# A change to a kernel

A Trainium2 kernel in Tile. Each change is traced through the code before it is run; then its result is given, and at the end why.

## The inputs

The reference program's inputs, by name, type and shape:

~~~text
x: float32 [4, 32, 128, 128]
L0_conv_norm1_w: float32 [1]
L0_conv_norm1_b: float32 [1]
L0_conv_Kcw: float32 [1, 32, 32, 17, 2]
L0_conv_Ksw: float32 [32, 1]
L0_conv_Qcw: float32 [1, 32, 32, 17, 2]
L0_conv_Qsw: float32 [32, 1]
L0_conv_Vcw: float32 [1, 32, 32, 17, 2]
L0_conv_Vsw: float32 [32, 1]
L0_conv_Pcw: float32 [32, 1, 64, 33, 2]
L0_conv_Psw: float32 [1, 32]
L0_conv_attn_w: float32 [1]
L0_conv_attn_b: float32 [1]
L0_conv_norm2_w: float32 [1]
L0_conv_norm2_b: float32 [1]
L0_conv_m0cw: float32 [1, 1, 64, 33, 2]
L0_conv_m0sw: float32 [1, 1]
L0_conv_m1cw: float32 [1, 1, 64, 33, 2]
L0_conv_m1sw: float32 [1, 1]
L0_conv_mon_w: float32 [1]
L0_conv_mon_b: float32 [1]
L1_attn_W1: float32 [256, 16]
L1_attn_b1: float32 [16]
L1_attn_w2: float32 [16, 1]
L1_attn_b2: float32 [1]
L1_ffn_router_w: float32 [128, 8]
L1_ffn_router_b: float32 [8]
L1_ffn_expert_w: float32 [8, 128, 128]
L1_ffn_expert_b: float32 [8, 128]
~~~

## The kernel

This version passes the check below. Parts that the changes do not touch are left out, as marked.

~~~python
import numpy as np
import concourse.bass as bass
import concourse.tile as tile
from concourse import mybir
from concourse.masks import make_identity
F32 = mybir.dt.float32
AF = mybir.ActivationFunctionType
ALU = mybir.AluOpType
AX = mybir.AxisListType
PSUM = bass.MemoryType.PSUM
P = 128
B, T, H, C = 4, 32, 128, 128
NH = 32
KX, KY = 64, 33
KA = 17
KP = 9
GI = 8
# ... lines 18 to 21 left out
NE = 8
IC = 1024
NB = IC // P
QC = 512
QB = QC // P
(N1W, N1B, AW, AB, N2W, N2B, MW, MB, S0, S1, B2) = range(11)
B1, W2, RB = 11, 27, 43
NSMALL = 51
def _constants():
# ... lines 31 to 46 left out
    same = (p[:, None] % 32 == np.arange(32)[None, :]).astype(np.float64)
# ... lines 48 to 53 left out
    pairs = np.concatenate([np.tile(eye, (4, 1)), np.concatenate([eye, eye, -eye, -eye])], 1)
# ... lines 55 to 86 left out
    twice_low = np.where((p == 0) | (p == KY + 1), 2.0, 1.0)
    last_row = np.where(p % 4 == 3, 2.0, 1.0)
# ... lines 89 to 110 left out
def _inv_std(nc, small, out, var, eps, nhalf):
    n = out.shape[1]
    ve = small.tile([P, n], F32, name="ve", tag=f"ve{n}")
# ... lines 114 to 117 left out
):
    nc = tc.nc
    pools = [tc.tile_pool(name="l0_const", bufs=1), tc.tile_pool(name="l0_ps", bufs=2, space=PSUM)]
    pools.append(tc.tile_pool(name="l0_x", bufs=2))
    right = [
        tc.tile_pool(name="l0_gb", bufs=1, side="right"),
        tc.tile_pool(name="l0_modes", bufs=1, side="right"),
    ]
    const, ps, images, values, modes = (p.__enter__() for p in pools + right)
    def behind(later, earlier):
        tc.add_manual_dep(
            later.ins,
            earlier.ins.name,
            mybir.DependencyInfo(mybir.DependencyClass.NoSync, mybir.DependencyReason.DATA),
            reason="order",
        )
    def load(b, earlier=None):
# ... lines 135 to 146 left out
    loaded = load(0)
# ... lines 148 to 151 left out
    at = [0]
# ... lines 153 to 160 left out
    same, block = columns(32), columns(4)
# ... lines 162 to 167 left out
    twice_low, last_row, half_zero = (columns(1) for _ in range(3))
    par = const.tile([P, NSMALL], F32, name="par")
    nc.sync.dma_start(out=par, in_=small_row.partition_broadcast(P))
    ident = const.tile([P, P], F32, name="ident")
# ... lines 172 to 190 left out
    work = [
        tc.tile_pool(name="l0_grp", bufs=2),
        tc.tile_pool(name="l0_small", bufs=1),
    ]
    grp, small = (p.__enter__() for p in work)
    pools += work
    flip = [0]
    def evacuate(out, in_, sign=1.0):
        flip[0] = (flip[0] + 1) % 3
        if flip[0]:
            nc.scalar.activation(out, in_, AF.Copy, scale=sign)
        else:
            nc.vector.tensor_scalar(out, in_, sign, None, ALU.mult)
    def per_image(name):
        return small.tile([P, T], F32, name=name, tag=name)
    def scalars(op, name, a, b):
        out = per_image(name)
        if isinstance(b, float) or b.shape[1] == 1:
            nc.vector.tensor_scalar(out, a, b, None, op)
        else:
            nc.vector.tensor_tensor(out, a, b, op)
        return out
    roots = {}
    def inv_std(name, var, n=T):
        ve, r = (one(f"{name}{k}", n) for k in ("_ve", ""))
        t = small.tile([P, n], F32, name=f"{name}_t", tag=f"inv_t{n}")
        nc.vector.tensor_scalar(ve, var, 1e-5, None, ALU.add)
        log = nc.scalar.activation(r, ve, AF.Ln)
        if name == "gn_r" and "gelu" in roots:
            behind(log, roots["gelu"])
        roots[name] = nc.scalar.activation(r, r, AF.Exp, scale=-0.5)
        nc.vector.tensor_mul(t, r, r)
        nc.vector.tensor_mul(t, t, ve)
        nc.vector.tensor_scalar(t, t, -0.5, 1.5, ALU.mult, ALU.add)
        nc.vector.tensor_mul(r, r, t)
        return r, ve
    def stats(name, st, tag="wide"):
# ... lines 228 to 236 left out
        m = ps.tile([P, 2, T], F32, name="m", tag=tag)
# ... lines 238 to 244 left out
        x0 = ps.tile([P, 2, T], F32, name="x0", tag="wide")
        nc.tensor.matmul(x0[:, 0], rows, pk[:, 0], start=True, stop=True)
        for r, part in ((0, rows[:, 64:]), (64, rows[:, :64])):
            nc.tensor.matmul(x0[r : r + 64, 1], part, pk[:, 0], start=True, stop=True)
        flat = small.tile([P, 2, T], F32, name="flat", tag="flat")
        nc.vector.tensor_copy(flat, x0)
        return mean, var, flat
    def half_rows(images, z, last):
        for k in range(0, GI, 4):
            pz = ps.tile([P, 4, 2, KX], F32, name="pz", tag="a")
# ... lines 255 to 262 left out
            nc.scalar.copy(z[:, k : k + 4], pz[:, :, :, :32])
            nc.scalar.copy(last[:, :, k : k + 4], pz[:, :, :, 32].rearrange("p t r -> p r t"))
        return mm
    def four_rows(images, z, k, copy, at=None):
        pz = ps.tile([P, 4, P], F32, name="pz", tag="a")
        for j in range(4):
            nc.tensor.matmul(pz[:, j], images[(k if at is None else at) + j], rows, start=True, stop=True)
        return copy(z[:, k : k + 4], pz)
    def first_step(images, z):
        for k in range(0, GI, 4):
            four_rows(images, z, k, evacuate)
    def inverse(spec, take):
        for k in range(0, GI, 4):
            pv2 = ps.tile([2 * KY, 4, P], F32, name="pv2", tag="a")
# ... lines 277 to 283 stand in the diff
            take(k, four)
    GROUPS = range(0, T, GI)
    HALVES = range(2)
    def image(a, g, slot):
        return 16 * a + 8 * (slot // 2) + 2 * g + slot % 2
    def row_products(spec, a, ahead=(), slots=range(4), wide=None):
        wide = wide or [ps.tile([P, 2, 512], F32, name="y1", tag="wide") for _ in range(2)]
        for slot in slots:
# ... lines 292 to 304 left out
        roots["rows"] = mm
        return wide
    def four_images(wide, g, copy, v_ring=dict(tag="v", bufs=3), tag="b"):
        v = grp.tile([P, 4, C], F32, name="v1", **v_ring)
        copied = copy(v.rearrange("p k c -> p (k c)"), wide[g // 2][:, g % 2])
        four = ps.tile([P, 4, C], F32, name="four", tag=tag)
        return four, nc.tensor.matmul(four, inv, v, start=True, stop=True), copied
    def back(spec, a, take, begun=(), copy=None, apart=False):
        wide, *ready = begun or [row_products(spec, a)]
        for g in range(4):
            four, inverted, roots["v"] = (
                ready[g]
                if g < len(ready)
                else four_images(
                    wide,
                    g,
                    copy or evacuate,
# ... lines 322 to 328 left out
    def sums(name, matrix, src, tag="wide"):
        m = ps.tile(list(src.shape), F32, name=name, tag=tag)
        summing[name] = nc.tensor.matmul(m, matrix, src, start=True, stop=True)
        return m
    def one(name, n=1):
        return small.tile([P, n], F32, name=name, tag=name)
    def image_squares(xt, earlier=None):
        parts = []
        for g in GROUPS:
            xx2 = grp.tile([P, GI, C], F32, name="xx2", tag="pr", bufs=6)
            square = nc.scalar.activation(xx2, xt[:, g : g + GI], AF.Square)
            if earlier is not None:
                behind(square, earlier)
            parts.append(xx2)
# ... lines 343 to 349 stand in the diff
                for k, src in enumerate((xt[:, 4 * m : 4 * m + 4], xx2[:, 4 * h : 4 * h + 4])):
                    r = 64 * k + 32 * (m % 2)
                    mm = nc.tensor.matmul(
                        rows8[r : r + 32],
                        one_of_8[:, 7 - m : 39 - m],
                        src,
                        start=m < 2,
                        stop=m > 5,
                    )
                    products.append(mm)
        ev = grp.tile([P, 4, C], F32, name="ev", tag="pr", bufs=6)
        copied = nc.scalar.copy(ev, rows8)
        if earlier is not None:
# ... lines 363 to 369 stand in the diff
                nc.tensor.matmul(s12[k][:, j::4], ev[r, j], one_row[r], start=True, stop=True)
        sv = small.tile([P, 2, T], F32, name="sv", tag="sv")
        for k in range(2):
            nc.vector.tensor_copy(sv[:, k], s12[k])
        return sv
    def group_moments(sv, earlier=None):
        tot = one("tot", 2)
        nc.vector.tensor_reduce(tot, sv, AX.X, ALU.add)
        mg = sums("mg", group, tot)
        if earlier is not None:
            behind(summing["mg"], earlier)
        gm = one("gm")
        nc.vector.tensor_copy(gm, mg[:, 0:1])
        gv = one("gv")
        nc.vector.tensor_mul(gv, gm, gm)
        nc.vector.tensor_tensor(gv, mg[:, 1:2], gv, ALU.subtract)
        shift = one("shift")
        nc.vector.tensor_scalar(shift, gm, -128.0, None, ALU.mult)
        return sv, gm, gv, shift
    def image_scales(sv, gm, gv, shift):
        gr, _ = inv_std("gn_r", gv, 1)
        gs = one("gs")
        nc.vector.tensor_mul(gs, gm, gr)
        colg = small.tile([P, NX], F32, name="colg", tag="colg")
        nc.vector.tensor_scalar(colg, cols, gr, None, ALU.mult)
        gs128 = one("gs128")
        nc.vector.tensor_scalar(gs128, gs, 128.0, None, ALU.mult)
        gg = one("gg")
        nc.vector.tensor_mul(gg, gs, gs128)
        gr2 = one("gr2")
        nc.vector.tensor_mul(gr2, gr, gr)
        grs = one("grs")
        nc.vector.tensor_scalar(grs, gs, gr, -2.0, ALU.mult, ALU.mult)
        nc.vector.tensor_scalar(sv[:, 1], sv[:, 1], gr2, gg, ALU.mult, ALU.add)
        nc.vector.scalar_tensor_tensor(sv[:, 1], sv[:, 0], grs, sv[:, 1], ALU.mult, ALU.add)
        nc.vector.tensor_scalar(sv[:, 0], sv[:, 0], gr, gs128, ALU.mult, ALU.subtract)
        sv_op = nc.vector.tensor_scalar(sv, sv, 1.0 / NPIX, None, ALU.mult)
        both = small.tile([P, 2, 32], F32, name="both", tag="both")
        nc.vector.tensor_scalar(both[:, 0], of_group, gr, None, ALU.mult)
        nc.vector.tensor_scalar(both[:, 1], of_group, gs, -1.0, ALU.mult, ALU.mult)
        return both, colg, shift, sv, sv_op
    def image_weights(sv, earlier):
        my = sums("my", ones, sv, "a")
        behind(summing["my"], earlier)
        ym, yv = per_image("ym"), per_image("yv")
# ... lines 415 to 424 stand in the diff
        both, colg, shift, sv, _ = normed
        by_group = small.tile([P, 2, 32], F32, name="by_group", tag="by_group")
# ... lines 427 to 440 stand in the diff
            it = ps.tile([P, GI // 2, NX], F32, name="it", tag="b")
            for j in range(GI // 2):
                mm = nc.tensor.matmul(
                    it[:, j], z[:, 2 * j : 2 * j + 2].rearrange("p t r x -> p (t r x)"), colg, start=True, stop=True
                )
                if g == GI and then is not None:
                    behind(mm, summing["ms"])
            k = g % half // 2
            roots["fold"] = nc.scalar.copy(folded[g // half][:, k : k + GI // 2], it[:, :, : 2 * n])
        def unfold(a):
            fold = folded[a]
            t = slice(half * a, half * a + half)
            scale = ysc[:, t].rearrange("p (k i) -> p i k", i=2)
            em = ps.tile([P, 2, 512], F32, name="em", tag="wide")
            em = em[:, :, : 2 * pairs * KP].rearrange("p i (m k y) -> p i m k y", m=2, y=KP)
            for m, w in enumerate((slice(32, 96), slice(0, 64))):
                for k, (trig, c0) in enumerate(((of_cos, n), (of_sin, 0))):
                    for e in range(2):
                        for i in range(2):
                            r = slice(64 * i, 64 * i + 64)
                            nc.tensor.matmul(
                                em[64 * e : 64 * e + 64, i, m],
                                trig[r, w],
                                fold[r, :, c0 + e : c0 + e + 2 * KP : 2],
# ... lines 465 to 467 left out
            std = ps.tile([P, 2, 512], F32, name="std", tag="wide")
            std = std[:, :, : pairs * n].rearrange("p i (k y) -> p i k y", y=n)
            for i in range(2):
                r = slice(64 * i, 64 * i + 64)
                nc.tensor.matmul(std[:, i], of_cos[r, 96:], fold[r, :, n:], start=True, stop=False)
            for i in range(2):
                r = slice(64 * i, 64 * i + 64)
                nc.tensor.matmul(std[:, i, :, :KY], of_sin[r, 96:], fold[r, :, :KY], start=False, stop=True)
            for m, dst in enumerate((xe, xm)):
                nc.vector.tensor_tensor(
                    dst[:, :, t].rearrange("p y (k i) -> p i k y", i=2),
                    em[:, :, m],
                    scale.unsqueeze(3).to_broadcast([P, 2, pairs, KP]),
                    ALU.mult,
                )
            bias = par[:1, N1B : N1B + 1].to_broadcast([1, half])
            nc.vector.tensor_copy(xe[:1, 0, t], bias)
            nc.vector.tensor_copy(xm[32:33, 0, t], par[32:33, N1B : N1B + 1].to_broadcast([1, half]))
            if a == 0:
                nc.scalar.copy(xe[:, :, T:], xe[:, :, t])
            nc.vector.tensor_tensor(
                xx[:, t].rearrange("p (k i) y -> p i k y", i=2),
                std,
                scale.unsqueeze(3).to_broadcast([P, 2, pairs, n]),
                ALU.mult,
# ... lines 493 to 501 stand in the diff
                    nc.sync.dma_start(
                        out=dst[t, part, 32 - x0 : KX - x0].rearrange("t x y -> x t y"),
                        in_=src[KX * part + x0 : KX * part + x0 + 32, :, :KY],
                    )
        def edge_row():
            m = 2 * n - 1
            o32 = ps.tile([m, T], F32, name="o32", tag="a")
            nc.tensor.matmul(o32, colg[:, n:], z32[:, 0], start=True, stop=False)
            nc.tensor.matmul(o32, colg[:, :m], z32[:, 1], start=False, stop=True)
# ... lines 511 to 538 stand in the diff
                nc.scalar.copy(by_group, groups)
            if g == GI and then is not None:
                then(made)
            nc.scalar.activation(z[:, :, 0, 0], z[:, :, 0, 0], AF.Identity, bias=shift)
            if waiting:
                columns_of(*waiting.pop())
            if g == 3 * GI:
                unfold(0)
            waiting.append((g, z))
# ... lines 548 to 557 stand in the diff
        for ri, op in enumerate((ALU.add, ALU.subtract)):
# ... lines 559 to 565 stand in the diff
        of_row = []
        for ri, (b, d, op) in enumerate(
            ((v_re, v_im, ALU.subtract), (v_im, v_re, ALU.add))
        ):
            g = grp.tile([P, KX // 4, KY], F32, name=f"g{ri}", tag="fold")
            behind(nc.scalar.activation(g, pw[:, :, :, ri], AF.Identity, scale=hv[:, 2:3]), roots["fold"])
# ... lines 572 to 575 left out
            of_row.append(g.rearrange("p x y -> p (x y)"))
        return of_row
    def spread_values(picked, scored, softmax, inverted):
        n = KX * KY // 8
        for q in range(4):
            for k in range(2):
                rows_of = picked[:, k, q].rearrange("p s n -> p (s n)")
                for ri in range(2):
                    to = ps.tile([P, 2, 512], F32, name="gw", tag="wide")[:, :, :n]
                    for h in range(2):
                        mm = nc.tensor.matmul(
                            to[:, h], rows_of, of_row[ri][:, n * h : n * h + n], start=True, stop=True
                        )
                        behind(mm, scored)
                    part = gb[:, k, ri, 2 * n * q : 2 * n * q + 2 * n].rearrange("p (h m) -> p h m", h=2)
                    if ri and (q or k):
                        behind(nc.vector.tensor_copy(part, to), inverted)
                    else:
                        copied = nc.scalar.copy(part, to)
                        if q or k:
                            behind(copied, softmax)
    def steps(a, *dims):
        return bass.AP(tensor=a.tensor, offset=a.offset, ap=[a.ap[0], *dims])
    def attention_weights(b, front, hooks=None):
        xx, (xe, xm), _, (x32, w32), *_ = front
        half = T // 2
        nd = half + 1
        xp = ps.tile([P, KP, T + half], F32, name="xp", tag="wide")
        copied = nc.scalar.copy(xp, xe)
        masked = 2 * KP
        hm = modes.tile([P, T, masked], F32, name=f"hm_{b}", tag="hm")
        ahead = hooks[4](copied) if hooks else None
        copied = nc.scalar.activation(hm[:, :, 1:], xx[:, :, 1:masked], AF.Identity, scale=high)
        if ahead is not None:
            behind(copied, ahead)
        nc.scalar.activation(hm[:, :, 0], xx[:, :, 0], AF.Identity, scale=half_high)
        tt = [P, T, nd]
        so = ps.tile([P, 2, T], F32, name="so", tag="b")
        xs, xh = per_image("xs"), per_image("xh")
        nc.scalar.copy(xs, xx[:, :, KY])
        copied = nc.scalar.activation(xh, xx[:, :, KY], AF.Copy, scale=0.5)
# ... lines 617 to 679 left out
        mx = small.tile([2 * NH, half], F32, name="mx", tag="mx")
        nc.vector.tensor_reduce(mx, sc, AX.X, ALU.max)
        less = grp.tile(nn, F32, name="less", tag="v", bufs=3)
        nc.vector.tensor_tensor(less, sc, mx.unsqueeze(2).to_broadcast(nn), ALU.subtract)
        copy = hooks[3](scored) if hooks else None
        ex = grp.tile([2 * NH, half, 2, T], F32, name="ex", tag="pr", bufs=6)
        softmax = nc.scalar.activation(ex, less.unsqueeze(2).to_broadcast([2 * NH, half, 2, T]), AF.Exp)
        if hooks:
            behind(softmax, copy)
        sm = small.tile([2 * NH, half], F32, name="sm", tag="mx")
        nc.vector.tensor_reduce(sm, ex[:, :, 0], AX.X, ALU.add)
        inverted = nc.vector.reciprocal(sm, sm)
        ph = grp.tile([2 * NH, T, half], F32, name="ph", tag="pr", bufs=6)
        for h in range(2):
            r = slice(32 * h, 32 * h + 32)
            first = ex.rearrange("n t r d -> n (t r d)")[r, T - half * h :]
            product = nc.gpsimd.tensor_tensor(
                ph[r],
                steps(first, [1, T], [2 * T - 1, half]),
                sm[r].unsqueeze(1).to_broadcast([32, T, half]),
                ALU.mult,
            )
            if ahead is not None:
# ... lines 703 to 705 left out
        prd = dram.tile([2, T, 16, T], F32, name=f"prd_{b}")
        pr = big.tile([P, 4, 2, T], F32, name=f"pr_{b}", tag="prob")
        for k in range(2):
            for h in range(2):
                p0 = 32 * h + 16 * k
                nc.sync.dma_start(
                    out=prd[k, :, :, 16 * h : 16 * h + 16].rearrange("s n t -> n s t"),
                    in_=ph[p0 : p0 + 16],
                )
            read = nc.sync.dma_start(
# ... lines 716 to 722 stand in the diff
        by_four = small.tile([P, 2, 4, 4], F32, name="by_four", tag="cp")
        for h in range(2):
            r = slice(32 * h, 32 * h + 32)
            cm = ps.tile([P, 4], F32, name="cm", tag="a")
            for t in range(16):
                j = 32 * (t % 4)
                mm = nc.tensor.matmul(
                    cm[j : j + 32, t // 4 : t // 4 + 1], ph[r, :, t], pv[r], start=True, stop=True
                )
                if earlier is not None:
                    behind(mm, earlier)
            nc.vector.tensor_tensor(
                by_four[:, h],
                block.unsqueeze(1).to_broadcast([P, 4, 4]),
                cm.unsqueeze(2).to_broadcast([P, 4, 4]),
                ALU.mult,
            )
        cp = ps.tile([P, 2, T], F32, name="cp", tag="a")
        nc.tensor.matmul(cp[:, 0], alike, by_four.rearrange("p h k j -> p (h k j)"), start=True, stop=True)
        nc.vector.scalar_tensor_tensor(cp[:, 1], cp[:, 0], own, same, ALU.mult, ALU.add)
        bd = small.tile([P, 4, T], F32, name="bd", tag="bd")
        nc.vector.tensor_tensor(
            bd,
            block.unsqueeze(2).to_broadcast([P, 4, T]),
            cp[:, 1].unsqueeze(1).to_broadcast([P, 4, T]),
            ALU.mult,
        )
        by_part = small.tile([P, 2, T], F32, name="by_part", tag="by_part")
        nc.vector.tensor_tensor(
            by_part,
            turn_of.unsqueeze(2).to_broadcast([P, 2, T]),
# ... lines 754 to 759 stand in the diff
    kq_rev = prep.tile([KX, 2, NH, 2], F32, name="kq_rev")
    nc.sync.dma_start(out=kq_rev, in_=kq_mirror)
    kq = [(kq_raw[:, n], kq_rev[:, n]) for n in range(2)]
    skip = prep.tile([P, 2, NH], F32, name="skip")
    nc.sync.dma_start(out=skip, in_=heads_row[: 2 * NH].partition_broadcast(P))
    hv = prep.tile([P, 4], F32, name="hv")
    nc.sync.dma_start(out=hv, in_=heads_by_row)
    v_raw = prep.tile([P, KX // 4, KA, 2], F32, name="v_raw")
    nc.sync.dma_start(out=v_raw, in_=v_modes.rearrange("n (q x) y r -> (n q) x y r", q=4))
# ... lines 769 to 774 left out
    normed = image_scales(*group_moments(image_moments(image_rows(loaded, image_squares(loaded))[0])))
    front = spectra_of_images(0, loaded, normed)
    shape = [P, KP, NH]
    parts = []
    for n in range(2):
        raw, rev = kq[n]
        for ri, op in enumerate((ALU.add, ALU.subtract)):
            c0 = raw[:KX, 0, :, ri]
            behind(nc.vector.tensor_tensor(c0, c0, rev[:, :, ri], op), normed[4])
            nc.vector.tensor_scalar(c0, c0, 0.5, None, ALU.mult)
        re = raw[:, :, :, 0]
        by_head = skip[:, n].unsqueeze(1).to_broadcast(shape)
        behind(nc.vector.tensor_tensor(re, re, by_head, ALU.add), normed[4])
        parts.append((re, raw[:, :, :, 1]))
    (k_re, k_im), (q_re, q_im) = parts
    for dst, a, c, op in (
        (w_re, q_re, q_im, ALU.add),
        (w_im, q_im, q_re, ALU.subtract),
    ):
        t = prep.tile(shape, F32, name="wt", tag="wt")
        nc.vector.scalar_tensor_tensor(dst, a, 128.0, k_re, ALU.mult, ALU.mult)
# ... lines 796 to 801 stand in the diff
    qkd = prep.tile([NH, NH], F32, name="qkd")
    nc.vector.tensor_scalar(qkd, ident[:NH, :NH], qk1, None, ALU.mult)
    pq = ps.tile([P, NH], F32, name="pq", tag="a")
    nc.tensor.matmul(pq, ones[:NH], qkd, start=True, stop=True)
    nc.vector.tensor_copy(qk, pq)
    nc.vector.tensor_mul(pv, hs[:, 2:3], hs[:, 3:4])
    prep_pool.__exit__(None, None, None)
    pools.append(tc.tile_pool(name="l0_big", bufs=1))
    right.append(tc.tile_pool(name="l0_xb", bufs=4, side="right"))
    big, late = (p.__enter__() for p in (pools[-1], right[-1]))
    weights = attention_weights(0, front)
    picked = grp.tile([P, 2, 4, 8, 16], F32, name="picked", tag="z")
    for k in range(2):
# ... lines 815 to 821 stand in the diff
    first_rev = const.tile([P, 3], F32, name="first_rev")
    nc.sync.dma_start(out=first_rev, in_=first_mirror)
    mask_columns = const.tile([P, 1, 4], F32, name="mask_columns")
    nc.sync.dma_start(out=mask_columns, in_=mcols)
    mask_rows = const.tile([P, 1, 2, KX], F32, name="mask_rows")
    nc.sync.dma_start(out=mask_rows, in_=mrows)
    def mode_tables(earlier):
        c0 = first_table[:, 0]
        for part, op in ((slice(0, 1), ALU.add), (slice(1, 3), ALU.subtract)):
            behind(nc.vector.tensor_tensor(c0[:, part], c0[:, part], first_rev[:, part], op), earlier)
        nc.vector.tensor_scalar(c0, c0, 0.5, None, ALU.mult)
# ... lines 833 to 836 left out
        for n in range(1):
# ... lines 838 to 848 left out
            c0 = const.tile([P, 4], F32, name=f"column{n}")
            behind(nc.vector.tensor_scalar(c0[:, :2], col, 1.0 / 256, None, ALU.mult), earlier)
            nc.vector.tensor_scalar(c0[:64, 1:2], c0[:64, 1:2], -1.0, None, ALU.mult)
# ... lines 852 to 855 left out
            nc.vector.tensor_copy(c0[:, 3:4], h[:, 0:1])
            nc.vector.tensor_mul(h, h, h)
            nc.vector.tensor_tensor(c0[:, 2:3], h[:, 0:1], h[:, 1:2], ALU.add)
# ... lines 859 to 861 left out
            for r in (0, 64):
                nc.vector.tensor_copy(c0[r + 32 : r + 33, 2:3], h[r + 32 : r + 33, 0:1])
                nc.vector.memset(c0[r : r + 1, 2:4], 0.0)
            layers.append((w[:, 0], turned, (en, c0[:, 2:3]), (sq, c0[:, 3:4]), c0))
    for b in range(B):
        xt = loaded
        by_group = front[5]
        xd = front[2]
        pr = weights[0]
        q = big.tile([P, T, C], F32, name=f"q_{b}", tag="q")
        mixed = [inverted] if b else []
        def product(*args, **kw):
# ... lines 874 to 876 left out
            mixed.append(mm)
        def turn(c0):
            px = ps.tile([P, 4, P], F32, name="pxt", tag="b")
            for k in range(4):
                for j in range(4):
                    product(
                        px[32 * j : 32 * j + 32, k], xt[:, :, c0 + 4 * k + j], ident, start=True, stop=True
                    )
            xq = grp.tile([P, 4, P], F32, name="xq", tag="v", bufs=3)
            for k in range(4):
                g = c0 // 4 + k
                nc.scalar.activation(
# ... lines 889 to 891 left out
                    bias=by_group[:, 1, g : g + 1],
                    scale=by_group[:, 0, g : g + 1],
                )
            return c0, xq
        def skip(c0, xq):
            sk = ps.tile([P, 16, T], F32, name="sk", tag="b")
            for k in range(4):
                product(sk[:, 4 * k : 4 * k + 4], xq[:, k], bd, start=True, stop=True)
            nc.scalar.copy(q[:, :, c0 : c0 + 16], sk.rearrange("w c t -> w t c"))
        rs = big.tile([P, KX, KY], F32, name=f"rs_{b}", tag="rs")
        xy = big.tile([P, 2, KX * KY], F32, name=f"xy_{b}", tag="y")
# ... lines 903 to 909 stand in the diff
        ]
        turned, at_c = None, 0
        for x0 in range(0, KX, NK):
            nk = min(NK, KX - x0)
            m = nk * KY
            po = ps.tile([P, NK * KY], F32, name="po", tag="a")[:, :m]
            for i in range(4):
                xb = late.tile([P, 2, NK * KY], F32, name="xb", tag="xb")[:, :, :m]
                for r in range(2):
                    broadcast = nc.sync.dma_start(
                        out=xb[:, r],
                        in_=xd[8 * i : 8 * i + 8, r, 1 + x0 : 1 + x0 + nk]
                        .rearrange("s x y -> s (x y)")
                        .unsqueeze(1)
                        .to_broadcast([8, 16, m]),
                    )
                    if x0 and i == 0:
                        behind(broadcast, weights[3])
                if x0 and by_images:
                    to, of = by_images.pop(0)
                    nc.sync.dma_start(out=to, in_=of)
                xw = ps.tile([P, 2, 512], F32, name="xw", tag="wide")[:, :, :m]
                for r in range(2):
                    c = nc.scalar.copy(xw[:, r], xb[:, r])
                    if x0 == 0:
                        behind(c, roots["v"] if b else weights[4])
                for k in range(2):
                    us = []
                    for ri in range(2):
                        u = grp.tile([P, 2, NK * KY], F32, name="u", tag="pr", bufs=6)[:, :, :m]
                        gk = gb[:, k, ri, x0 * KY : x0 * KY + m].unsqueeze(1).to_broadcast([P, 2, m])
                        if ri == 0 and (k == 0 or i == 1 or i == 3 and x0 // NK % 2 == 0):
                            weighed = nc.gpsimd.tensor_tensor(u, xb, gk, ALU.mult)
                            if "added" in roots:
                                behind(weighed, roots["added"])
                        else:
                            weighed_last = nc.vector.tensor_tensor(u, xw, gk, ALU.mult)
                        us.append(u)
# ... lines 948 to 968 left out
        if b + 1 < B:
            loaded = load(b + 1, broadcast)
# ... lines 971 to 977 left out
        def rows_of(y0):
            n = min(8, KY - y0)
            py = ps.tile([P, 8, 2, T], F32, name="py", tag="ba"[y0 // 8 % 2])
# ... lines 981 to 991 left out
            copied = nc.scalar.copy(yf[:, :, :, y0 : y0 + n].rearrange("p t r y -> p y r t"), pys[y0])
# ... lines 993 to 1029 left out
        def flat_part(flat):
            c0 = layers[0][4]
# ... lines 1032 to 1038 left out
        if b + 1 < B:
            next_squares = image_squares(loaded, roots["rows_copied"])
# ... lines 1041 to 1050 left out
        qr, _ = inv_std("q_r", qv)
# ... lines 1052 to 1054 left out
        r2, _ = inv_std("r2", va)
# ... lines 1056 to 1058 left out
        def add_attention(g, earlier=None):
            for t in range(g, g + GI):
                added = nc.vector.scalar_tensor_tensor(
                    xr[:, t], q[:, t], ra[:, t : t + 1], xr[:, t], ALU.mult, ALU.add
                )
                if earlier is not None:
                    behind(added, earlier)
        def negative(spec, slots):
            return nc.scalar.activation(spec[:, slots, :64], spec[:, slots, P:], AF.Copy, scale=-1.0)
        def energy(s, sq, by_row, slots, earlier=None):
# ... lines 1069 to 1079 left out
        def spectra(src, ready=(), weights=(), earlier=None):
# ... lines 1081 to 1084 left out
            for a in HALVES:
# ... lines 1086 to 1109 left out
                nc.vector.tensor_tensor(
                    one_, px, by_re.unsqueeze(1).unsqueeze(1).to_broadcast(shape), ALU.mult
                )
                nc.vector.tensor_tensor(
                    two, px[:, :, ::-1], by_im.unsqueeze(1).to_broadcast(shape), ALU.mult
# ... lines 1115 to 1122 left out
        def weighed(name, sq, squares, weights, tag, s=None, earlier=None):
            by_row, by_column = weights
            if s is None:
                s = small.tile([P, GI], F32, name=f"{name}_r", tag="weighed")
                energy(s, sq, by_row, slice(0, GI))
            by_t = per_image(f"{name}_s")
            spread = [P, 4, 4, 2]
            nc.vector.tensor_tensor(
                by_t.rearrange("p (k g i) -> p k g i", g=4, i=2),
                block.unsqueeze(1).unsqueeze(3).to_broadcast(spread),
                s.rearrange("p (k i) -> p k i", i=2).unsqueeze(2).to_broadcast(spread),
# ... lines 1134 to 1137 left out
            if earlier is not None:
# ... lines 1139 to 1144 left out
        r0, ve = inv_std("r0", v0)
        hq = scalars(ALU.mult, "hq", ve, r0)
        nc.vector.tensor_scalar(hq, hq, par[:, S0 : S0 + 1], None, ALU.mult)
        hs0 = scalars(ALU.mult, "hs0", r0, r2)
        hb = scalars(ALU.mult, "hb", r2, qm)
        nc.vector.tensor_scalar(hb, hb, -1.0, par[:, N2B : N2B + 1], ALU.mult, ALU.add)
        nc.vector.tensor_scalar(hb, hb, par[:, S0 : S0 + 1], None, ALU.mult)
        gl = big.tile([P, T, C], F32, name=f"g_{b}", tag="y")
        st = grp.tile([P, T, 6], F32, name="st", tag="st")
        acts, fours, wide = [], {}, {}
        def in_order(act):
            if acts:
# ... lines 1157 to 1163 stand in the diff
                    pv2[:, j],
                    modes_of_q[:, 4 * k + j].rearrange("p r y -> p (r y)"),
                    inv,
                    start=True,
# ... lines 1168 to 1174 stand in the diff
            for j in range(4):
                mm = nc.tensor.matmul(fours[k][:, j], v[:, j], icol, start=True, stop=True)
            return mm
        def gelu(k):
            for j in range(4):
                t = 4 * k + j
# ... lines 1181 to 1183 left out
                roots["gelu"] = in_order(
# ... lines 1185 to 1190 left out
                    )
                )
                nc.vector.bn_stats(st[:, t], gl[:, t])
        def early_rows(k):
            h, k = divmod(4 * k, GI)
            if k == 0:
# ... lines 1197 to 1215 stand in the diff
            gelu(k)
            early_rows(k - 4)
        if b + 1 < B:
            summed = group_moments(sv, inverted)
        for g in GROUPS[2:]:
            add_attention(g, roots["gelu"])
        logarithms()
        if b + 1 == B:
            first((ps, images))
# ... lines 1225 to 1228 left out
        if b + 1 < B:
            normed = image_scales(*summed)
        sums_of = [small.tile([P, GI], F32, name=n, tag=n) for n in ("v1_r", "vc_r")]
        spec, sq = spectra(
# ... lines 1233 to 1235 left out
            normed[4] if b + 1 < B else None,
        )
        made = {}
        def coefficients(product=None):
            for t, w in zip(sums_of, layers[0][2:4]):
                energy(t, sq, w[0], slice(4, GI))
            tag = "a" if product is None else "wide"
            v1 = weighed("v1", sq, squares, layers[0][2], tag, sums_of[0], product)
            vc = weighed("vc", sq, squares, layers[0][3], tag, sums_of[1], product)
            r1, _ = inv_std("r1", v1)
            s1 = par[:, S1 : S1 + 1]
# ... lines 1247 to 1253 left out
            rm, _ = inv_std("rm", v1)
            nc.vector.tensor_scalar(rm, rm, par[:, MW : MW + 1], None, ALU.mult)
# ... lines 1256 to 1260 left out
            nc.vector.tensor_scalar(cq, cq, -1.0, par[:, AB : AB + 1], ALU.mult, ALU.add)
            nc.vector.tensor_scalar(cq, cq, par[:, MB : MB + 1], None, ALU.add)
# ... lines 1263 to 1265 left out
        if b + 1 < B:
            front = spectra_of_images(b + 1, loaded, normed, coefficients)
# ... lines 1268 to 1293 left out
        if b + 1 < B:
# ... lines 1295 to 1315 left out
            def third_quarter(scores, copied):
                for t in range(late_ones, T):
                    act = scale(t)
                    behind(act, copied)
                ready.append(act)
                begun.append(row_products(spec, 0, (scores,), range(2)))
                return add_scaled(images_of[2])
            def begin(scored):
                row_products(spec, 0, (scored,), range(2, 4), begun[0])
                begun.append(four_images(begun[0], 0, nc.scalar.copy))
                behind(begun[1][2], ready[0])
                return begun[1][2]
            def rest(softmax, product):
                roots["added"] = add_scaled(images_of[3])
                behind(roots["added"], product)
            weights = attention_weights(b + 1, front, (first_half, third_quarter, rest, begin, first_ones, factored))
# ... lines 1332 to 1336 left out
        for a in HALVES:
            groups = [slice(16 * a + g, 16 * a + g + GI) for g in (0, GI)]
            def last(images, four):
                g = images[0] - 16 * a
                to = xr[:, 16 * a : 16 * a + 16].rearrange("p (k t) c -> p k t c", k=2)[:, :, g : g + 2]
                added = nc.vector.tensor_tensor(to, to, four.rearrange("p (k t) c -> p k t c", k=2), ALU.add)
                if a == 0:
                    behind(added, weights[7])
# ... lines 1345 to 1355 left out
            if b + 1 < B:
                if a:
                    begun = [row_products(spec, a)]
                    rows_last = roots["rows"]
                inverted = back(spec, a, last, begun, nc.scalar.copy)
# ... lines 1361 to 1367 stand in the diff
                    behind(stored, weights[3])
    for p in reversed(pools):
        p.__exit__(None, None, None)
def layer1(tc, x1, w1t_in, signs, vec17, expert_w, expert_b, router_w, small_row, out):
    nc = tc.nc
    nblk = T
    before, images = yield
    first_pool = tc.tile_pool(name="l1_first", bufs=1, side="right")
    first = first_pool.__enter__()
    spare = images.tile([P, T, C], F32, name="spare", tag="x")
    pools, banks = [], []
    def misc(name):
        if not pools:
            return before.tile([P, 512], F32, name=name, tag="wide")
        banks.append(banks.pop(0))
        return ps.tile([P, 512], F32, name=name, tag=banks[-1])
    ident = first.tile([P, P], F32, name="ident1")
    make_identity(nc, ident)
# ... lines 1386 to 1394 left out
    for s, dst in ((0, mq), (1, mk)):
        pm = misc("pm")
        nc.tensor.matmul(pm[:, :P], w1t[:, s], sg[:A], start=True, stop=True)
        nc.vector.tensor_copy(dst, pm[:, :P])
# ... lines 1399 to 1402 left out
    one = first.tile([P, 1], F32, name="one1")
    nc.vector.memset(one, 1.0)
    pc = misc("pc")
    for k, m in enumerate((mk, mq)):
        nc.tensor.matmul(pc[:, k : k + 1], m, one, start=True, stop=True)
# ... lines 1408 to 1415 left out
    def norm_pieces(src, dst, nb, beside=True):
        def stat(tag, n):
            if not pools:
                return first.tile([P, NB * n], F32, name=tag, tag=tag)
            return small.tile([P, NB * n], F32, name=tag, tag=tag, bufs=3)
# ... lines 1421 to 1441 left out
        after = [(NONE, 0.6, 0.0, lambda k=k: aggregate(k)) for k in range(0, nb, 4)]
# ... lines 1443 to 1451 left out
    def normed(xc, dst, b, i0, beside):
        nc.sync.dma_start(out=xc, in_=x1[b, i0 : i0 + NB].rearrange("t w c -> w t c"))
        load = [(NONE, 0.0, 0.0, lambda: None), gap] * 2
        sums, after = norm_pieces(xc, dst, NB, beside)
# ... lines 1456 to 1506 left out
    live = {}
# ... lines 1508 to 1515 left out
    _, place, pieces = begin(0)
# ... lines 1517 to 1522 left out
    pools += [
        tc.tile_pool(name="l1_const", bufs=1),
        tc.tile_pool(name="l1_keys", bufs=1),
        tc.tile_pool(name="l1_work", bufs=2),
        tc.tile_pool(name="l1_small", bufs=2),
        tc.tile_pool(name="l1_ps", bufs=1, space=PSUM),
    ]
    const, other_keys, work, small, ps = (p.__enter__() for p in pools)
    banks.append("m")
    tc.keep_in_program_order(nc.scalar.preload_act_table_set("natural_log_exp_and_others"))
    par = const.tile([P, NSMALL], F32, name="par1")
# ... lines 1534 to 1573 left out
    def finish(b, i0, nb, att, last=False):
# ... lines 1575 to 1577 left out
        def stat(tag):
            return small.tile([P, NB], F32, name=tag, tag=tag)[:, :nb]
# ... lines 1580 to 1597 left out
        hot1, hot2, wgt = (
            small.tile([P, NB, NE], F32, name=n, tag=n, bufs=3)[:, :nb] for n in ("hot1", "hot2", "wgt")
        )
        top1, top2, vm, w1 = (stat(n) for n in ("top1", "top2", "vm", "w1"))
        at = {}
# ... lines 1603 to 1627 left out
        def weights():
# ... lines 1629 to 1659 left out
        sums, after = norm_pieces(xc, x2, nb)
# ... lines 1661 to 1684 left out
    def operands(u, part):
        c, _, _, parts = units[u]
# ... lines 1687 to 1696 left out
    def two_parts(name):
        return [
            ps.tile([P, g.stop - g.start, 512], F32, name=f"{name}{k}", tag=f"{name}{k}")
# ... lines 1700 to 1707 left out
    def products(u):
        todo = []
        if u < len(units):
            live[u, "d"] = two_parts("d")
            dst = groups_of("d", live[u, "d"])
# ... lines 1713 to 1719 left out
        for o, g, (_, turn), k, q in sorted(todo, key=lambda t: t[2]):
# ... lines 1721 to 1732 left out
        for e, jb, of, q0, c0, c1 in todo:
# ... lines 1734 to 1753 left out
    _, place, todo = begin(1)
# ... lines 1755 to 1763 left out
    def step(pieces, n):
        kind, left, _, piece = pieces.pop(0)
# ... lines 1766 to 1772 left out
    with tc.manual_schedule():
        for u in range(len(units) + 4):
# ... lines 1775 to 1792 left out
            if 0 <= u - 2 < len(units):
                c, h, _, parts = units[u - 2]
# ... lines 1795 to 1800 left out
            if 0 <= u - 4 < len(units):
                attend(u - 4)
                c, h, is_last, _ = units[u - 4]
# ... lines 1804 to 1952 left out
        for _ in second:
# ... lines 1954 to 1956 left out
~~~

## The check

Each version is built for the chip and then run in the instruction-level simulator with its race detector on. The run must end, and the outputs must be finite and agree with the reference within bounds. A version can fail by a data race, a semaphore race, a deadlock, NaN or inf, wrong values, a read of memory that it has not written, or a refusal by the build. The simulator fills memory that was never written with NaN and refuses most reads of bytes that still belong to an earlier tile. Tile gives a tile its slot at its first write; tiles of one tag take their slots in the order in which the code first writes them, while other ready work may be reordered; a deadlock over slots is found when the kernel is built.

## Change 1, to the kernel above

~~~diff
--- before.py
+++ after.py
@@ -277,7 +277,7 @@
             for j in range(4):
                 nc.tensor.matmul(pv2[:, j], spec[:, k + j], inv, start=True, stop=True)
             v = grp.tile([2 * KY, 4, P], F32, name="v", tag="v", bufs=3)
-            evacuate(v, pv2)
+            nc.scalar.copy(v, pv2)
             four = ps.tile([P, 4, C], F32, name="four", tag="b")
             for j in range(4):
                 nc.tensor.matmul(four[:, j], v[:, j], icol, start=True, stop=True)
@@ -343,7 +343,7 @@
         return parts
     def image_rows(xt, parts, earlier=None):
         products = []
-        rows8 = ps.tile([P, 4, C], F32, name="rows8", tag="a")
+        rows8 = ps.tile([P, 4, C], F32, name="rows8", tag="b")
         for g, xx2 in zip(GROUPS, parts):
             for h in range(2):
                 m = g // 4 + h
@@ -363,7 +363,7 @@
             behind(copied, earlier)
         return ev, products
     def image_moments(ev):
-        s12 = [ps.tile([P, T], F32, name=f"s{t}", tag="a") for t in "ab"]
+        s12 = [ps.tile([P, T], F32, name=f"s{t}", tag="b") for t in "ab"]
         for j in range(4):
             for k in range(2):
                 r = slice(64 * k, 64 * k + 64)
@@ -415,10 +415,10 @@
         nc.vector.tensor_copy(ym, my[:, 0])
         nc.vector.tensor_mul(yv, ym, ym)
         nc.vector.tensor_tensor(yv, my[:, 1], yv, ALU.subtract)
-        yr, _ = inv_std("n1_r", yv)
+        yr, ve = inv_std("n1_r", yv)
         ysc = per_image("n1_s")
         scaled = nc.vector.tensor_scalar(ysc, yr, par[:, N1W : N1W + 1], None, ALU.mult)
-        return ysc, scaled
+        return ysc, yr, ve, scaled
     prep_pool = tc.tile_pool(name="l0_prep", bufs=1)
     prep = prep_pool.__enter__()
     def spectra_of_images(b, xt, normed, then=None):
@@ -427,14 +427,12 @@
         n = 1 + KY
         xx = modes.tile([P, T, n], F32, name=f"xx_{b}", tag="xx")
         xd = dram.tile([T, 2, KX + 1, KY], F32, name=f"xd_{b}")
-        xu = dram.tile([T, 2, KX + 1, KY], F32, name=f"xu_{b}")
         xe = modes.tile([P, KP, T + T // 2], F32, name=f"xe_{b}", tag="xe")
         xm = modes.tile([P, KP, T], F32, name=f"xm_{b}", tag="xm")
         z32 = small.tile([P, 2, T], F32, name="z32", tag="z32")
         half = T // 2
         pairs = half // 2
         folded = {}
-        unscaled = []
         def columns_of(g, z):
             if g % half == 0:
                 folded[g // half] = grp.tile([P, pairs, 2 * n], F32, name="fold", tag="fold")
@@ -493,9 +491,13 @@
             )
             nc.vector.tensor_copy(xx[:1, t, 0], bias)
             plain = grp.tile([P, half, KY], F32, name="plain", tag="fold")
-            nc.scalar.copy(plain.rearrange("p (k i) y -> p i k y", i=2), std[:, :, :, :KY])
-            unscaled.append((t, plain))
-            to_rows(xd, t, xx[:, t])
+            nc.vector.tensor_tensor(
+                plain.rearrange("p (k i) y -> p i k y", i=2),
+                std[:, :, :, :KY],
+                yr[:, t].rearrange("p (k i) -> p i k", i=2).unsqueeze(3).to_broadcast([P, 2, pairs, KY]),
+                ALU.mult,
+            )
+            to_rows(xd, t, plain)
         def to_rows(dst, t, src):
             for part in range(2):
                 for x0 in (32, 0):
@@ -511,28 +513,23 @@
             x32 = small.tile([m, T], F32, name="x32", tag="x32")
             nc.vector.tensor_tensor(x32, o32, ysc[:m], ALU.mult)
             u32 = small.tile([m, T], F32, name="u32", tag="u32")
-            nc.vector.tensor_scalar(u32, o32, twice_low[:m], None, ALU.mult)
+            nc.vector.scalar_tensor_tensor(u32, o32, twice_low[:m], yr[:m], ALU.mult, ALU.mult)
             w32 = small.tile([m, T], F32, name="w32", tag="w32")
             nc.vector.tensor_scalar(w32, x32, edge[:m], None, ALU.mult)
-            for dst, src in ((xd, x32), (xu, u32)):
-                t32 = ps.tile([T, m], F32, name="t32", tag="a")
-                nc.tensor.matmul(t32, src, ident[:m, :m], start=True, stop=True)
-                s32 = small.tile([T, 2 * n], F32, name="s32", tag="s32" if src is x32 else "s32u")
-                nc.scalar.copy(s32[:, :m], t32)
-                edge_rows.append((dst, s32))
-            store_edge(*edge_rows[0])
+            t32 = ps.tile([T, m], F32, name="t32", tag="a")
+            nc.tensor.matmul(t32, u32, ident[:m, :m], start=True, stop=True)
+            s32 = small.tile([T, 2 * n], F32, name="s32", tag="s32")
+            nc.scalar.copy(s32[:, :m], t32)
+            nc.sync.dma_start(
+                out=xd[:, :, KX], in_=s32.rearrange("t (r y) -> t r y", r=2)[:, :, :KY]
+            )
             return x32, w32
-        edge_rows = []
-        def store_edge(dst, s32):
-            nc.sync.dma_start(
-                out=dst[:, :, KX], in_=s32.rearrange("t (r y) -> t r y", r=2)[:, :, :KY]
-            )
         waiting = []
         for g in GROUPS:
             z = grp.tile([P, GI, 2, 32], F32, name="z", tag="z")
             made = half_rows([xt[:, g + t] for t in range(GI)], z, z32[:, :, g : g + GI])
             if g == (GI if b == 0 else 0):
-                ysc, scaled = image_weights(sv, made)
+                ysc, yr, ve, scaled = image_weights(sv, made)
             if g == 2 * GI:
                 groups = sums("bg", ones, both, "a")
                 behind(summing["bg"], made)
@@ -548,10 +545,7 @@
         columns_of(*waiting.pop())
         edges = edge_row()
         unfold(1)
-        for t, plain in unscaled:
-            to_rows(xu, t, plain)
-        store_edge(*edge_rows[1])
-        return xx, (xe, xm), xd, edges, ysc, by_group, xu
+        return xx, (xe, xm), xd, edges, ysc, by_group, (yr, ve)
     def value_weights():
         shape = [P, KX // 4, KA]
         t1, t2 = (prep.tile(shape, F32, name=f"v{n}", tag=f"t{n}") for n in (1, 2))
@@ -559,7 +553,6 @@
             for c0, rev in ((v_raw[:, :, 0, ri], v_rev), (pw[:, :, 0, ri], p_rev)):
                 behind(nc.vector.tensor_tensor(c0, c0, rev[:, :, ri], op), normed[4])
                 nc.vector.tensor_scalar(c0, c0, 0.5, None, ALU.mult)
-            nc.vector.tensor_scalar(c0[:, -1:], c0[:, -1:], last_row, None, ALU.mult)
         v_re, v_im = (v_raw[:, :, :, ri] for ri in range(2))
         p1 = prep.tile(shape, F32, name="p1")
         behind(nc.scalar.activation(p1, pw[:, :, :KA, 0], AF.Identity, bias=hv[:, 3:4]), roots["fold"])
@@ -716,7 +709,12 @@
                 out=pr[:, :, k], in_=prd[k].rearrange("(i s) n t -> (s n) i t", i=4)
             )
         return pr, scores, ph, read, softmax, scored, copied, inverted
-    def skip_matrix(ph, ysc, earlier=None):
+    def skip_matrix(ph, front, earlier=None):
+        ysc, (yr, ve) = front[4], front[6]
+        root = scalars(ALU.mult, "root", ve, yr)
+        root = scalars(ALU.mult, "root", same, root)
+        own_root = one("own_root")
+        nc.vector.tensor_reduce(own_root, root, AX.X, ALU.add)
         sel = scalars(ALU.mult, "sel", same, ysc)
         own = one("own")
         nc.vector.tensor_reduce(own, sel, AX.X, ALU.add)
@@ -754,6 +752,7 @@
             cp[:, 1].unsqueeze(1).to_broadcast([P, 2, T]),
             ALU.mult,
         )
+        nc.vector.tensor_scalar(by_part, by_part, own_root, None, ALU.mult)
         return bd, by_part
     kq_raw = prep.tile([P, 2, KP, NH, 2], F32, name="kq_raw")
     nc.sync.dma_start(out=kq_raw, in_=kq_modes)
@@ -796,6 +795,8 @@
         nc.vector.scalar_tensor_tensor(t, c, 128.0, k_im, ALU.mult, ALU.mult)
         nc.vector.tensor_tensor(dst, dst, t, op)
         nc.vector.tensor_scalar(dst[:, 0], dst[:, 0], of_low, None, ALU.mult)
+    for v in (v_raw.rearrange("p x y r -> p (x y r)"), hv[:, 2:3]):
+        behind(nc.vector.tensor_scalar(v, v, par[:, N1W : N1W + 1], None, ALU.mult), normed[4])
     of_row = value_weights()
     qk1 = prep.tile([NH, 1], F32, name="qk1")
     nc.vector.tensor_scalar(qk1, qs, ks, 128.0, ALU.mult, ALU.mult)
@@ -815,7 +816,7 @@
         made = nc.scalar.copy(picked[:, k], steps(ident[:, 64 * k :], [1, 4], [0, 8], [4, 16]))
         behind(made, weights[6])
     spread_values(picked, weights[5], weights[4], weights[7])
-    bd, by_part = skip_matrix(weights[2], front[4])
+    bd, by_part = skip_matrix(weights[2], front)
     layers = []
     first_table = const.tile([P, KY, 3], F32, name="first_table")
     nc.sync.dma_start(out=first_table, in_=first_modes)
@@ -903,7 +904,7 @@
         xs = xy[:, 0].rearrange("p (x y) -> p x y", y=KY)
         yf = xy[:, 1].rearrange("p (t r y) -> p t r y", r=2, y=KY)
         by_images = [
-            (xs[64 * part + 32 * r : 64 * part + 32 * r + 32, to], front[6][:, r, of])
+            (xs[64 * part + 32 * r : 64 * part + 32 * r + 32, to], front[2][:, r, of])
             for part in range(2)
             for r in range(2)
             for to, of in ((slice(0, KX // 2 + 1), slice(KX // 2, KX + 1)), (slice(KX // 2 + 1, KX), slice(1, KX // 2)))
@@ -1157,7 +1158,7 @@
                 behind(act, acts[-1])
             acts.append(act)
             return act
-        def inverse_of(k):
+        def to_columns(k):
             pv2 = ps.tile([2 * KY, 4, P], F32, name="pv2", tag="a")
             for j in range(4):
                 nc.tensor.matmul(
@@ -1168,7 +1169,12 @@
                     stop=True,
                 )
             v = grp.tile([2 * KY, 4, P], F32, name="v", tag="v", bufs=3)
-            in_order(nc.scalar.copy(v, pv2))
+            copied = nc.scalar.copy(v, pv2)
+            if acts:
+                in_order(copied)
+            columns_of_q[k] = v
+        def inverse_of(k):
+            v = columns_of_q[k]
             if k % 2 == 0:
                 wide[k // 2] = ps.tile([P, 2, 4, C], F32, name="fours", tag="wide")
             fours[k] = wide[k // 2][:, k % 2]
@@ -1197,19 +1203,25 @@
                 early.append(grp.tile([P, GI, P], F32, name="z1", tag="z"))
             in_order(four_rows([gl[:, 8 * h + k + t] for t in range(4)], early[h], k, nc.scalar.copy, 0))
         early = []
+        columns_of_q = {}
         for k in range(4):
+            to_columns(k)
             inverse_of(k)
+        to_columns(4)
+        if b + 1 < B:
+            ev, _ = image_rows(loaded, next_squares)
+            sv = image_moments(ev)
+        to_columns(5)
+        to_columns(6)
         add_attention(0)
         gelu(0)
-        if b + 1 < B:
-            ev, _ = image_rows(loaded, next_squares, roots["gelu"])
-            sv = image_moments(ev)
         gelu(1)
-        add_attention(GI, roots["gelu"])
         inverse_of(4)
         inverse_of(5)
+        to_columns(7)
         gelu(2)
         gelu(3)
+        add_attention(GI, roots["gelu"])
         inverse_of(6)
         inverted = inverse_of(7)
         for k in range(4, 8):
@@ -1361,7 +1373,7 @@
             else:
                 back(spec, a, last_scaled, apart=True)
             if a and b + 1 < B:
-                bd, by_part = skip_matrix(weights[2], front[4], rows_last)
+                bd, by_part = skip_matrix(weights[2], front, rows_last)
             for i in groups:
                 stored = nc.sync.dma_start(out=x1[b, i].rearrange("t w c -> w t c"), in_=xr[:, i])
                 if b + 1 < B:
~~~

### Trace

1. The diff, hunk by hunk.
   - `inverse`: the copy `evacuate(v, pv2)` becomes `nc.scalar.copy`.
   - `image_rows` / `image_moments`: `rows8` and `s12` move from PSUM tag "a" to "b".
   - `image_weights`: returns `yr` and `ve` as well.
   - `spectra_of_images`: `xu` and `unscaled` go; `plain` is now `std * yr` and feeds `xd`; the edge row is `o32 * twice_low * yr`; one `t32`/`s32`; `front[6]` is `(yr, ve)`.
   - `value_weights`: the `last_row` multiply goes.
   - `skip_matrix`: takes `front`, builds `root` twice and `own_root`, and scales `by_part`.
   - Preparation: `v_raw` and `hv[:, 2:3]` are multiplied by `N1W`.
   - `by_images` reads `front[2]`.
   - Main loop: `to_columns` is split from `inverse_of`; image rows, attention adds and gelus are reordered.
   - Both `skip_matrix` calls pass `front`.

2. Scalar copy in `inverse`. ScalarE may read PSUM and write SBUF, and both tiles have shape [66, 4, 128]. `flip` no longer advances there, which only changes the engines of later `evacuate` calls. Closed.

3. PSUM tags. `ps` has bufs=2. "wide" takes 4 KiB, two banks, twice; "a" and "b" take one bank twice each: 4 + 2 + 2 = 8 banks. `rows8` is 4·128·4 = 2048 bytes, one bank. Are two "b" slots enough? `rows8` is last read by `nc.scalar.copy(ev, rows8)`. `s12[0]` and `s12[1]` then hold two slots at once; they are written by matmuls reading `ev` and read by `tensor_copy(sv[:, k], s12[k])`. If `rows8` has one slot, `s12[1]` needs it after the `ev` copy, which its own matmul already needs. No cycle. Accumulation in `rows8`: products write 32 rows per quadrant with `start=m < 2`, unchanged.

4. `plain`. Output [P, 2, 16, 33] on VectorE: one PSUM input `std` and one SBUF input `yr`, broadcast. That meets the limit of one PSUM tensor input per VectorE instruction that the Trainium skill's PSUM page states. `half` = 16 images, `pairs` = 8, so the rearranged shapes are [P, 2, 8, 33] on both sides. `yr` is written in `image_weights` at g = 8 or 0, before `unfold(0)` at g = 24. Closed.

5. Edge row. `u32` has m = 67 rows; `scalar_tensor_tensor(u32, o32, twice_low[:m], yr[:m], ...)` has one PSUM tensor, a [67, 1] scalar and one SBUF tensor. `s32` is 68 wide, with columns 0..66 written. The DMA reads r=0: 0..32 and r=1: 34..66. All written. Closed.

6. Meaning of `xd`. It used to hold `xx` with the bias in the DC entry; it now holds `std*yr` with the raw mean. `xx`, `xe` and `xm` for the scores are unchanged. The DC term differs, and whether the later `q_r` normalization discards it depends on lines left out. The doubling of the last row at column 0 moves from the projection table to `twice_low`, which is consistent in direction. Not decided here.

7. `v_raw` scaling. It runs before `of_row = value_weights()`, and inside that function `nc.vector.tensor_tensor(c0, c0, rev[:, :, ri], op)` adds `v_rev` to the already scaled column 0. Is `v_rev` scaled too? The new loop covers only `v_raw` and `hv[:, 2:3]`, so column 0 becomes 0.5(N1W·c ± rev) unless a left-out line scales the mirror. This would be a wrong value when `N1W` differs from 1. It is possible, and it needs a run to show itself.

8. `skip_matrix`, first call, with front of b = 0. The lines are:
   `root = scalars(ALU.mult, "root", ve, yr)`
   `root = scalars(ALU.mult, "root", same, root)`
   `scalars` begins with `out = per_image(name)`, and `per_image` is `small.tile([P, T], F32, name=name, tag=name)`. The pool is `tc.tile_pool(name="l0_small", bufs=1)`, and no bufs is given in the call. Tag "root" therefore has one slot.
   - First call: tile R1 is made and its first write is `tensor_tensor(R1, ve, yr)`, since `yr` has 32 columns. R1 takes the slot.
   - Second call: tile R2 is made under the same tag. Its first write is `tensor_tensor(R2, same, R1)`.

9. Can R2 get a slot? R2 is given a slot at its first write, and the only slot belongs to R1. R1 is released after all of its accessors, and the last of them is the same instruction, which reads R1 as `b`. The instruction needs the slot freed before it can be issued, and the release needs that instruction done. This is a cycle of one instruction with its own release.

10. Is there a way out? Might the second call be in place on the same tile? `scalars` always calls `per_image`, which calls `small.tile` again, and rebinding the Python name `root` does not change the read of R1. The passing code's in-place updates, such as `nc.vector.tensor_scalar(hq, hq, ...)`, pass an existing tile as output and do not allocate. `sel = scalars(ALU.mult, "sel", same, ysc)` reads a tile of another tag. Could the branch avoid the read? Both branches read `a` and `b`. Could a larger slot count apply? `small` is the second pool in `work`, with bufs=1, bound by `grp, small = ...`. Nothing printed breaks the cycle.

11. Remainder of `skip_matrix`. ve·yr is sqrt(ve), the inverse of `yr`, and the diagonal pick through `same` gives one value per partition, as `own` does. The scale of `by_part` is then right in value. `yr` and `ve` have tags "n1_r" and "n1_r_ve" with one slot each, and the next write comes in the next `image_weights`, after this call. Closed.

12. `to_columns`. Tag "v" has bufs=3. For k = 0..3 each v is read by its own `inverse_of`. Then v4, v5 and v6 fill the three slots; `inverse_of(4)` and `inverse_of(5)` read v4 and v5 before `to_columns(7)` takes a slot. "wide": the tiles for k = 0,1 and 2,3 fill both slots; `inverse_of(4)` needs the first back after gelu(0) and gelu(1), both already issued; `inverse_of(6)` follows gelu(2) and gelu(3). `if acts: in_order(copied)` leaves the first copies unchained, which adds no edge backwards. The "pr" tag holds four squares plus `ev`, 5 of 6. No second cycle shows.

13. Weighing. Step 8 lies on the unconditional path `bd, by_part = skip_matrix(weights[2], front)` and does not depend on schedule or data; slot deadlocks are found when the kernel is built, so it is met before any run. The mirror column of step 7 and the DC question of step 6 could only appear in values afterwards. The forecast is a deadlock over the single slot of tag "root" in `l0_small`.

Verdict before the run: it deadlocks (chance of passing: 4 in 100).

### Result

The version deadlocked.

~~~text
DeadlockException: Deadlock detected!
Tile root_685 (needed by I-686, InstTensorTensor from kernel.py::211) is waiting for a slot of tag 'root' (without tag= or offset=, a tile's tag is its name) of pool 'l0_small' (bufs=1); all of that tag's slots are held by root_683.
Tile py_1606 (needed by I-1607, InstMatmult from kernel.py::985) is waiting for a slot of tag 'b' of pool 'l0_ps' (bufs=2); all of that tag's slots are held by py_1471, py_1528.
If the tiles on a line above must be live at the same time, raise bufs= for their tag or give some of them another tag.
  line 1945, in kernel: with tile.TileContext(nc) as tc, tc.tile_pool(
~~~

## Trying a fix

Steps 8 and 9 name it: `root_685` needs the one slot that `root_683` holds until I-686 has read it. The repair must write in place. `py_1606`, behind `py_1471` and `py_1528`, likely starves on the missing `by_part`. Step 7's unscaled `v_rev` is mended too.

~~~diff
--- before.py
+++ after.py
@@ -713,5 +713,5 @@
         ysc, (yr, ve) = front[4], front[6]
         root = scalars(ALU.mult, "root", ve, yr)
-        root = scalars(ALU.mult, "root", same, root)
+        nc.vector.tensor_mul(root, same, root)
         own_root = one("own_root")
         nc.vector.tensor_reduce(own_root, root, AX.X, ALU.add)
@@ -796,5 +796,5 @@
         nc.vector.tensor_tensor(dst, dst, t, op)
         nc.vector.tensor_scalar(dst[:, 0], dst[:, 0], of_low, None, ALU.mult)
-    for v in (v_raw.rearrange("p x y r -> p (x y r)"), hv[:, 2:3]):
+    for v in (v_raw.rearrange("p x y r -> p (x y r)"), v_rev, hv[:, 2:3]):
         behind(nc.vector.tensor_scalar(v, v, par[:, N1W : N1W + 1], None, ALU.mult), normed[4])
     of_row = value_weights()
~~~

`tensor_mul` takes no second tile, so tag `root` keeps one live tile per call and `by_part` can be made; no space is added. Scaling `v_rev` gives both halves of column 0 the factor `N1W`. The remaining risks are that the two `py` tiles wait for something else, and that the DC entry of `xd` or the moved doubling gives wrong values through left-out lines. A pass is likelier than not. Chance of passing: 80 in 100.

The patched version passed the check.

The run confirms the cure: with the second product written in place the build orders every instruction, and no `py` tile is left without a slot, though `by_part` as its cause stays a guess. "must write in place" is too strong: a second tag would also do. That `v_rev` was unscaled rests on left-out lines; no run tested that hunk alone. Nothing of the change is given up; the patched version was not run on a chip.

## Why change 1 failed

The deciding rule is that a tile gets its slot at its first write and keeps it until its accessors are done. It comes from the stated check and Tile's release scheme; the tag and `bufs=1` come from the code. An instruction that reads the holder of a tag's only slot therefore cannot also first-write that tag's next tile.

Before the change `skip_matrix` called `scalars` once, for "sel", and printed updates such as that of `hq` wrote to an existing tile.

On a chip. The build stops while the instructions are being ordered, so no program exists and nothing reaches a chip.

The trace in hindsight. The forecast was right. Steps 8 to 10 decided it. Step 4 first gives the output of the new multiply as [P, 2, 16, 33], which is false: with `pairs` = 8 it is [P, 2, 8, 33], as the same step says later, and the forecast did not turn on it. Steps 6 and 7 rested on left-out lines: the DC term of `xd`, and whether `v_rev` is scaled. The patched version keeps the first unchanged and passes, so it does not fail the check. It scales `v_rev`, so its run does not show whether step 7's mirror column would have failed. Step 12 found no second cycle, and the run agrees: the new orders on tags "a", "b", "v" and "wide" are free of deadlock in the patched version.

To carry over. When a change passes a helper's result back into the same helper under the same name, check whether the helper allocates a tile with that name as tag: an instruction that first-writes a new tile of a tag can never get its slot while all the tag's slots are held by tiles that it, or an instruction that waits for it, has still to read. With `bufs=1` one such tile is enough.
